# A change to a kernel

A Trainium2 kernel in Tile. Each change is traced through the code before it is run; then its result is given, and at the end why.

## The inputs

From the reference program:

~~~python
kernel_name = 'mk_gps_d1_gnn_r16_01db31'
~~~

The reference program's inputs, by name, type and shape:

~~~text
x: float32 [3125, 256]
src: int32 [53125]
dst: int32 [53125]
edge_weight: float32 [53125]
L0_gnn_W: float32 [256, 256]
L0_gnn_b: float32 [256]
L0_mix_Wq: float32 [256, 256]
L0_mix_Wk: float32 [256, 256]
L0_mix_Wv: float32 [256, 256]
L0_mix_Wm: float32 [256, 256]
L0_mix_W1: float32 [512, 512]
L0_mix_W2: float32 [512, 256]
L0_mix_g1: float32 [256]
L0_mix_b1: float32 [256]
L0_mix_g2: float32 [256]
L0_mix_b2: float32 [256]
L0_ffn_gate_w: float32 [256, 16]
L0_ffn_gate_b: float32 [16]
L0_ffn_w1: float32 [16, 256, 512]
L0_ffn_w2: float32 [16, 256, 512]
L0_ffn_w3: float32 [16, 512, 256]
~~~

## The kernel

This version passes the check below. Parts that the changes do not touch are left out, as marked.

~~~python
from contextlib import ExitStack, nullcontext
import concourse.bass as bass
import concourse.tile as tile
from concourse import mybir
from concourse._compat import with_exitstack
from concourse.masks import make_identity
F32 = mybir.dt.float32
BF16 = mybir.dt.bfloat16
I32 = mybir.dt.int32
AF = mybir.ActivationFunctionType
ALU = mybir.AluOpType
AX = mybir.AxisListType
PSUM = bass.MemoryType.PSUM
DRAM = bass.MemoryType.DRAM
N = 3125
C = 256
E = 53125
P = 128
V = 125
NT = N // V
H = 8
D = C // H
NE = 16
F = 512
LANES = 128
NU = (2 * N + NE * (LANES - 1)) // LANES
PAIRS = NU // 2
NL = 2 * PAIRS + NE
PAIR_STEPS = (0, 20, PAIRS)
ODD_STEPS = (0, 5, 9, NE)
EARLY = 6
EARLY_TILES = 15
XW = C + 2
EJ = E // V
GN = 5
NG = N // GN
GC = NG // V
WIN = 128
PARTS = ((0, 4), (4, 8), (8, 16), (16, NT))
RND = 12582912.0
ATT_EPS = 1e-6
# ... lines 42 to 49 stand in the diff
def tile_gps_layer(ctx: ExitStack, tc: tile.TileContext, a: dict, out: bass.AP):
    nc = tc.nc
    const = ctx.enter_context(tc.tile_pool(name="const", bufs=1))
    small = ctx.enter_context(tc.tile_pool(name="small", bufs=4))
    dram = ctx.enter_context(tc.tile_pool(name="dram", bufs=1, space=DRAM))
    xn_d = dram.tile([N, XW], F32, name="xn_d")
    y_d = dram.tile([NT * P, C], F32, name="y_d")
    first_d = dram.tile([NG, 1], I32, name="first_d")
    adj_d = [dram.tile([P, 25, t1 - t0, P], F32, name=f"adj_d{i}") for i, (t0, t1) in enumerate(PARTS)]
    def row_bcast(src, n, name, pool=const):
        t = pool.tile([P, n], F32, name=name)
        nc.gpsimd.dma_start(t, bass.AP(tensor=src.tensor, offset=src.offset, ap=[[0, P], [1, n]]))
        return t
    def rsqrt(var, n):
        v = small.tile([P, 13], F32, name="rs_v")[:, :n]
        hv = small.tile([P, 13], F32, name="rs_h")[:, :n]
        bits = small.tile([P, 13], I32, name="rs_b")[:, :n]
# ... lines 67 to 70 left out
        nc.vector.tensor_scalar(bits, v.bitcast(I32), 1, None, op0=ALU.logical_shift_right)
        nc.vector.tensor_scalar(y.bitcast(I32), bits, -1.0, float(0x5F3759DF), op0=ALU.mult, op1=ALU.add)
        for _ in range(3):
# ... lines 74 to 81 left out
    def rounded(to, src, by, shift):
        nc.vector.tensor_scalar(to, src, 1.0 / by, -shift / by, op0=ALU.mult, op1=ALU.add)
        nc.vector.tensor_scalar(to, to, RND, RND, op0=ALU.add, op1=ALU.subtract)
    def placed(node, pool, shape, name):
        hi = pool.tile(shape, F32, name=f"{name}_a")
        rounded(hi, node, 125.0, 62.0)
        r = pool.tile(shape, F32, name=f"{name}_r")
        nc.vector.scalar_tensor_tensor(r, hi, -125.0, node, op0=ALU.mult, op1=ALU.add)
        t = pool.tile(shape, F32, name=f"{name}_t")
        rounded(t, r, 5.0, 2.0)
        nc.vector.scalar_tensor_tensor(r, t, -5.0, r, op0=ALU.mult, op1=ALU.add)
        row = pool.tile(shape, F32, name=f"{name}_p")
        nc.vector.scalar_tensor_tensor(row, r, 25.0, hi, op0=ALU.mult, op1=ALU.add)
        return t, r, row
    ident = const.tile([128, 128], F32, name="ident")
    make_identity(nc, ident)
    x_all = const.tile([P, NT, C], F32, name="x_all")
    iota_p = const.tile([128, P], F32, name="iota_p")
    nc.gpsimd.iota(iota_p, pattern=[[1, P]], base=0, channel_multiplier=0, allow_small_or_imprecise_dtypes=True)
    ones = const.tile([P, P], F32, name="ones")
    nc.gpsimd.memset(ones, 1.0)
    before = const.tile([V, V], F32, name="before")
    nc.gpsimd.affine_select(out=before, in_=ones[:V, :V], pattern=[[1, V]], compare_op=ALU.is_gt, fill=0.0,
                            base=0, channel_multiplier=-1)
    half_w = ExitStack()
    w_mix = half_w.enter_context(tc.tile_pool(name="w_mix", bufs=1, side="right"))
    work = half_w.enter_context(tc.tile_pool(name="work", bufs=3, side="right"))
    keys = w_mix.tile([128, 25, 13, 2, 2], BF16, name="keys")
    wgts = w_mix.tile([128, 25, 13, 3, 2], BF16, name="wgts")
    iota_2 = const.tile([128, P, 2], BF16, name="iota_2")
    nc.gpsimd.tensor_copy(iota_2, iota_p[:, :, None].to_broadcast([128, P, 2]))
    loops = const.tile([1, 1], I32, name="loops")
    logits = const.tile([P, NT, NE], F32, name="logits")
    mv_g = const.tile([P, NT, 2], F32, name="mv_g")
    n_more = const.tile([1, 3], I32, name="n_more")
    first = ExitStack()
    w_first = first.enter_context(tc.tile_pool(name="w_first", bufs=1))
# ... lines 119 to 140 stand in the diff
        if t == 19:
            nc.sync.dma_start(out[N:, :].rearrange("(p r) (k c) -> p (r k) c", r=2, k=2),
                              ones[:, None, :].to_broadcast([LANES, 4, P]))
    g1 = const.tile([128, 2], F32, name="g1")
    nc.gpsimd.dma_start(g1, a["g1"])
    b1 = const.tile([128, 2], F32, name="b1")
    nc.gpsimd.dma_start(b1, a["b1"])
    g2 = row_bcast(a["g2"], C, "g2", w_mix)
    gate_b = row_bcast(a["gate_b"], NE, "gate_b")
    gate_w = const.tile([128, 2, NE], F32, name="gate_w")
    nc.gpsimd.dma_start(gate_w, a["gate_w"].rearrange("(k p) e -> p k e", p=128))
    cb = w_mix.tile([P, C], F32, name="cb")
    nc.gpsimd.tensor_tensor(cb, b2, gnn_b, op=ALU.add)
    xnT = w_mix.tile([128, 2, NT * P], F32, name="xnT")
# ... lines 155 to 161 stand in the diff
    def bank_a(of=4 * P):
        return adj_ps.tile([128, 512], F32, name="pa")[:, :of].rearrange("p (i e) -> p i e", e=of // 4)
    kv = ExitStack()
    kv_ps = kv.enter_context(tc.tile_pool(name="kv_ps", bufs=1, space=PSUM))
    prep_pool = ExitStack()
    prep = prep_pool.enter_context(tc.tile_pool(name="prep", bufs=1))
    def windows():
        thr = prep.tile([V, GC], F32, name="thr")
        nc.gpsimd.iota(thr, pattern=[[GN * V, GC]], base=0, channel_multiplier=GN,
                       allow_small_or_imprecise_dtypes=True)
        heads = prep.tile([V, V], F32, name="heads")
        d0 = prep.tile([V, 1], F32, name="d0")
        nc.vector.tensor_copy(d0, dst_0)
        ins = nc.vector.tensor_scalar(heads, ident[:V, :V], d0, None, op0=ALU.mult)
        def busy(n):
            pd = bank_a()
            for i in range(n):
                nc.tensor.matmul(pd[:, i % 4, :], lhsT=ones, rhs=ones, start=True, stop=True)
# ... lines 180 to 186 stand in the diff
        shape = [V, GC, V]
        nc.vector.tensor_tensor(cmp_h, ph[:, None, :].to_broadcast(shape), thr[:, :, None].to_broadcast(shape),
                                op=ALU.is_lt)
        nc.vector.tensor_reduce(row_f, cmp_h, AX.X, ALU.add)
        nc.vector.tensor_scalar(row_f, row_f, -1.0, 0.0, op0=ALU.add, op1=ALU.max)
        row_i = prep.tile([V, GC], I32, name="row_i")
        nc.vector.tensor_copy(row_i, row_f)
        rows = prep.tile([V, GC, EJ], I32, name="rows")
        dst_v = a["dst"].rearrange("(p j) -> p j", p=V)
        for i in range(GC):
            nc.gpsimd.indirect_dma_start(out=rows[:, i, :], out_offset=None, in_=dst_v,
                                         in_offset=bass.IndirectOffsetOnAxis(ap=row_i[:, i : i + 1], axis=0))
        yield
        start_f = prep.tile([V, GC], F32, name="start_f")
        start_i = prep.tile([V, GC], I32, name="start_i")
        win = prep.tile([V, GC, WIN, 3], I32, name="win")
        for i in range(GC):
            at = slice(i, i + 1)
            cmp_r = prep.tile([V, EJ], BF16, name="cmp_r", bufs=2)
            nc.vector.tensor_tensor(cmp_r, rows[:, i, :], thr[:, at].to_broadcast([V, EJ]), op=ALU.is_lt)
            nc.vector.tensor_reduce(start_f[:, at], cmp_r, AX.X, ALU.add)
            nc.vector.scalar_tensor_tensor(start_f[:, at], row_f[:, at], float(EJ), start_f[:, at], op0=ALU.mult,
                                           op1=ALU.add)
            nc.vector.tensor_scalar(start_f[:, at], start_f[:, at], float(E - WIN), None, op0=ALU.min)
            nc.vector.tensor_copy(start_i[:, at], start_f[:, at])
            nc.gpsimd.indirect_dma_start(out=win[:, i, :, :].rearrange("p e w -> p (e w)"), out_offset=None,
                                         in_=a["edges"][:, :],
                                         in_offset=bass.IndirectOffsetOnAxis(ap=start_i[:, at], axis=0))
            if i < GC - 1:
                yield
        nc.sync.dma_start(first_d.rearrange("(i r) o -> r (i o)", r=V), start_i)
        yield
        shape = [V, GC, WIN]
        src_f = prep.tile(shape, F32, name="src_f")
        nc.vector.tensor_copy(src_f, win[:, :, :, 0])
        tile_s, _, row_s = placed(src_f, prep, shape, "src")
        yield
        dd = prep.tile(shape, F32, name="dd")
        nc.vector.tensor_tensor(dd, win[:, :, :, 1], thr[:, :, None].to_broadcast(shape), op=ALU.subtract)
        ok = prep.tile(shape, F32, name="ok")
        nc.vector.tensor_scalar(ok, dd, 0.0, None, op0=ALU.is_ge)
        nc.vector.scalar_tensor_tensor(ok, dd, float(GN - 1), ok, op0=ALU.is_le, op1=ALU.mult)
        key = prep.tile(shape, F32, name="key")
        nc.vector.scalar_tensor_tensor(key, tile_s, float(GN), dd, op0=ALU.mult, op1=ALU.add)
# ... lines 231 to 236 left out
        yield
        turned = prep.tile([128, 3, 25, 26], F32, name="turned")
        nc.gpsimd.memset(turned[:, :, :, 25:], 0.0)
        for h, of in enumerate((key, row_s, wgt)):
            for i0, n in ((0, 4), (4, 1)):
                pk = bank_a().rearrange("p i e -> p (i e)")
                for i in range(n):
                    nc.tensor.transpose(pk[:, i * V : (i + 1) * V], of[:, i0 + i, :], ident[:V, :V])
                nc.scalar.copy(turned[:, h, 5 * i0 : 5 * (i0 + n), :25],
# ... lines 246 to 249 left out
        for i in range(3):
            part = wgts.rearrange("p a b h j -> p (a b) h j")[:, :, i, :]
            nc.gpsimd.tensor_copy(part, pairs[:, 2])
            if i < 2:
                nc.gpsimd.tensor_tensor(pairs[:, 2], pairs[:, 2], part, op=ALU.subtract)
# ... lines 255 to 257 left out
        nc.vector.tensor_scalar(missed, pt, float(E), float(EJ), op0=ALU.is_lt, op1=ALU.mult)
        nc.vector.tensor_copy(loops, missed)
    def adjacency(part, ai, t, n, to):
        one = hot.tile([128, 2, 2, P, 2], BF16, name="one", bufs=4)
        wone = hot.tile([128, 2, 3, P, 2], BF16, name="wone")
        if t + 1 < NT:
            ql, w = keys[:, ai, t // 2 : t // 2 + 2], wgts[:, ai, t // 2 : t // 2 + 2]
            shape = [128, 4, P, 2]
            nc.vector.tensor_tensor(one.rearrange("p b h e j -> p (b h) e j"),
                                    iota_2[:, None, :, :].to_broadcast(shape),
                                    ql.rearrange("p b h j -> p (b h) j")[:, :, None, :].to_broadcast(shape),
                                    op=ALU.is_equal)
            shape = [128, 2, 3, P, 2]
            nc.vector.tensor_tensor(wone, one[:, :, 1:2, :, :].to_broadcast(shape),
                                    w[:, :, :, None, :].to_broadcast(shape), op=ALU.mult)
        else:
            for j in range(min(n, 2)):
                ql, w = keys[:, ai + j : ai + n : 2, t // 2, :, 0], wgts[:, ai + j : ai + n : 2, t // 2, :, 0]
                b = ql.shape[1]
                shape = [128, b, 2, P]
                nc.vector.tensor_tensor(one[:, :b, :, :, j], iota_p[:, None, None, :].to_broadcast(shape),
                                        ql[:, :, :, None].to_broadcast(shape), op=ALU.is_equal)
                shape = [128, b, 3, P]
                nc.vector.tensor_tensor(wone[:, :b, :, :, j], one[:, :b, 1:2, :, j].to_broadcast(shape),
                                        w[:, :, :, None].to_broadcast(shape), op=ALU.mult)
        pa = bank_a()
        for j in range(n):
            for i in range(3):
# ... lines 286 to 293 stand in the diff
            for t in range(t0, t1 - 3, 4):
                todo.append((part, ai, t, 4,
                             lambda d, ai=ai, t=t - t0: d[:, ai, t : t + 4, :]))
        if (t1 - t0) % 4:
            for ai in range(0, 25, 4):
                n = min(4, 25 - ai)
                todo.append((part, ai, t1 - 1, n,
# ... lines 301 to 307 stand in the diff
    less = w_mix.tile([P, NT], F32, name="less")
    v_ring = [w_mix.tile([P, 2, 129], F32, name=f"v_sb{i}") for i in range(3)]
    for v_sb in v_ring:
        nc.vector.memset(v_sb[:, :, 128:129], 1.0)
    ready = {}
    def deviations(t0, t1):
        ready[t0] = rsqrt(mv[:, t0:t1, 1], t1 - t0)
        nc.vector.tensor_scalar(by[:, t0:t1], ready[t0], 1.0, None, op0=ALU.add)
        nc.vector.scalar_tensor_tensor(less[:, t0:t1], mv[:, t0:t1, 0], -1.0, ready[t0], op0=ALU.mult, op1=ALU.mult)
    def moments(t0, t1):
        for i in range(t0, t1):
            stats(mv[:, i, :], x_all[:, i, :])
        for batch in BATCHES:
            if batch[1] == t1:
                deviations(*batch)
    pieces = windows()
    with tc.issue_after(next(pieces).ins):
        moments(*BATCHES[0])
    def normed(t):
        nonlocal rstd, r0
        for t0, t1 in BATCHES:
            if t == t0:
                rstd, r0 = ready.pop(t0), t0
        xn = work.tile([P, C], F32, name="xn", bufs=4)
        ins = nc.vector.tensor_scalar(xn, x_all[:, t, :], mv[:, t, 0:1], rstd[:, t - r0 : t - r0 + 1],
                                      op0=ALU.subtract, op1=ALU.mult)
        with tc.issue_after(ins.ins):
            for _ in range(LISTS.get(t, 0)):
                next(pieces, None)
            if t in AHEAD:
                moments(*AHEAD[t])
        ptr = a_ps.tile([128, 2, P], F32, name="tok", bufs=3)
        for k in range(2):
            nc.tensor.transpose(ptr[:, k, :], xn[:, k * 128 : (k + 1) * 128], ident)
        nc.scalar.copy(xnT[:, :, t * P : (t + 1) * P], ptr)
    def projected(t):
        cols = slice(t * P, (t + 1) * P)
        pyk = a_ps.tile([P, 2 * C], F32, name="big")
        pv = a_ps.tile([P, C], F32, name="tok", bufs=3)
        for k in range(2):
            nc.tensor.matmul(pyk, lhsT=xnT[:, k, cols], rhs=wcat[:, k, : 2 * C], start=(k == 0), stop=(k == 1))
        for k in range(2):
            last = nc.tensor.matmul(pv, lhsT=xnT[:, k, cols], rhs=wcat[:, k, 2 * C :], start=(k == 0), stop=(k == 1))
        ek = work.tile([P, C], F32, name="ek", bufs=2)
        nc.scalar.activation(ek, pyk[:, C:], AF.Exp)
        k_sb = work.tile([P, C], F32, name="k_sb")
        nc.scalar.activation(k_sb, pyk[:, C:], AF.Relu)
        nc.vector.scalar_tensor_tensor(k_sb, ek, 1.0, k_sb, op0=ALU.min, op1=ALU.add)
        v_sb = v_ring[t % 3]
        v_copy = nc.scalar.activation(v_sb[:, :, :128], pv.rearrange("p (c v) -> p c v", c=2), AF.Copy, scale=1.0 / N)
        nc.scalar.copy(y_all[:, t, :], pyk[:, :C])
        stored = nc.sync.dma_start(y_d[t * P : (t + 1) * P, :], y_all[:, t, :])
        with tc.issue_after(stored.ins):
            load_later(t)
        with tc.issue_after(v_copy.ins):
            nc.scalar.activation(x_all[:, t, :], x_all[:, t, :], AF.Identity, scale=by[:, t : t + 1],
                                 bias=less[:, t : t + 1])
        return last, k_sb, v_sb
    def summed(t, k_sb, v_sb):
# ... lines 367 to 372 stand in the diff
    for t in range(NT):
        if t == HOT:
            for _ in pieces:
                pass
            prep_pool.close()
# ... lines 378 to 456 stand in the diff
        rows = nbr.tile([P, NT - PARTS[-1][0], P], F32, name="nbr")[:, : t1 - t0, :]
        flat = adj_d[part].rearrange("q a t l -> (q a t l)")[t * size : t * size + P * (t1 - t0) * P]
        nc.sync.dma_start(rows, flat.rearrange("(p t l) -> p t l", p=P, l=P))
        return rows
    def messages(part, t, n, alone=False):
        t0, t1 = PARTS[part]
        if alone:
            pb = bank_a(2 * C)[:P].rearrange("p (a b) c -> p a (b c)", a=2)
        else:
            pb = b_ps.tile([P, 2, C], F32, name="pb")
        for i in range(n):
            rows = neighbours(part, t + i)
            for k in range(t0, t1):
                nc.tensor.matmul(pb[:, i, :], lhsT=rows[:, k - t0, :], rhs=y_all[:, k, :],
# ... lines 471 to 498 stand in the diff
            cols = slice(i * P, (i + 1) * P)
            pw = a_ps.tile([P, C], F32, name="tok", bufs=3)
            for k in range(2):
                nc.tensor.matmul(pw, lhsT=qT[:, k, cols], rhs=kvw[:, k, :], start=(k == 0), stop=(k == 1))
            stats(mv[:, i, :], pw)
            nc.scalar.copy(mw[:, i, :], pw)
            yield
        rstd = rsqrt(mv[:, :nt, 1], nt)
        mT = mix.tile([128, 2, GROUP * P], F32, name="mT", bufs=1)
        for i in range(nt):
            nc.vector.tensor_scalar(mw[:, i, :], mw[:, i, :], mv[:, i, 0:1], rstd[:, i : i + 1],
                                    op0=ALU.subtract, op1=ALU.mult)
            ptr = a_ps.tile([128, 2, P], F32, name="tok", bufs=3)
            for k in range(2):
                nc.tensor.transpose(ptr[:, k, :], mw[:, i, k * 128 : (k + 1) * 128], ident)
            for k in range(2):
                nc.scalar.activation(mT[:, k, i * P : (i + 1) * P], ptr[:, k, :], AF.Identity,
                                     bias=b1[:, k : k + 1], scale=g1[:, k : k + 1])
            yield
        hT = mix.tile([128, 4, GROUP * P], F32, name="hT", bufs=1)
        for j in range(4):
            ph = a_ps.tile([128, 512], F32, name="big")
            for k in range(4):
                rhs = xnT[:, k, c0 : c0 + w] if k < 2 else mT[:, k - 2, :w]
                nc.tensor.matmul(ph[:, :w], lhsT=w1[:, k, j * 128 : (j + 1) * 128], rhs=rhs,
# ... lines 524 to 529 stand in the diff
            po = a_ps.tile([P, C], F32, name="tok", bufs=3)
            for j in range(4):
                nc.tensor.matmul(po, lhsT=hT[:, j, i * P : (i + 1) * P], rhs=w2[:, j, :],
                                 start=(j == 0), stop=(j == 3))
            stats(mv2[:, i, :], po)
            nc.vector.scalar_tensor_tensor(hw[:, i, :], po, mv2[:, i, 0:1], g2, op0=ALU.subtract, op1=ALU.mult)
            if i < nt - 1:
                yield
        rstd = rsqrt(mv2[:, :nt, 1], nt)
        for i in range(nt):
# ... lines 540 to 560 stand in the diff
    half_w.close()
    ps.close()
    e_ps = ctx.enter_context(tc.tile_pool(name="e_ps", bufs=2, space=PSUM))
    def bank(name, bufs=2):
        return e_ps.tile([128, 2, 2 * LANES], F32, name=name, bufs=bufs)
    def bank_out():
        return bank("po", 3)
    def bank_turn():
        return bank("ptr", 1)
    def last_messages(t):
        part = len(PARTS) - 1
        t0, t1 = PARTS[part]
        rows = neighbours(part, t)
        pg = bank_out()[:, 0, :]
        for k in range(t0, t1):
            last = nc.tensor.matmul(pg, lhsT=rows[:, k - t0, :], rhs=y_all[:, k, :], start=(k == t0),
                                    stop=(k == t1 - 1))
        nc.vector.tensor_tensor(x_all[:, t, :], x_all[:, t, :], pg, op=ALU.add)
        stats(mv_g[:, t, :], x_all[:, t, :])
        nc.scalar.dma_start(out[t * V : (t + 1) * V, :], x_all[:V, t, :])
        return last
    route = ctx.enter_context(tc.tile_pool(name="route", bufs=1, side="right"))
    ew = ctx.enter_context(tc.tile_pool(name="ew", bufs=3, side="right"))
    ex = ctx.enter_context(tc.tile_pool(name="ex", bufs=2, side="right"))
    steps = ctx.enter_context(tc.tile_pool(name="steps", bufs=2, side="right"))
# ... lines 586 to 596 left out
    number = route.tile([V, NT, 2], I32, name="number")
    nc.gpsimd.iota(number, pattern=[[2 * V, NT], [1, 2]], base=1, channel_multiplier=2)
    part_i = route.tile([V, 2, NT, 2], I32, name="part_i")
# ... lines 600 to 604 left out
    nc.gpsimd.iota(spare, pattern=[[0, NL // 2], [LANES, 2]], base=N, channel_multiplier=1,
# ... lines 606 to 610 left out
    done = route.tile([V, NE], F32, name="done")
    MOST = 10
    def gate(t0, n, rows):
        rstd = rsqrt(mv_g[:, t0 : t0 + n, 1], n)
        for t in range(t0, t0 + n):
            xn = rows[:, t - t0, :C]
            nc.vector.tensor_scalar(xn, x_all[:, t, :], mv_g[:, t, 0:1], rstd[:, t - t0 : t - t0 + 1],
                                    op0=ALU.subtract, op1=ALU.mult)
            ptr = bank("ph0")[:, :, :P]
            for k in range(2):
                nc.tensor.transpose(ptr[:, k, :], xn[:, k * 128 : (k + 1) * 128], ident)
            xT = steps.tile([128, 2, P], F32, name="xT")
            nc.scalar.copy(xT, ptr)
# ... lines 624 to 627 left out
    def routing(t0, n, rows):
        tiles = slice(t0, t0 + n)
# ... lines 630 to 633 left out
        def over_e(t):
            return t[:, :, None].to_broadcast(full)
        def over_t(t):
            return t[:, None, :].to_broadcast(full)
        prb, tmp, m = step("prb", NE), step("tmp", NE), step("m")
        nc.vector.tensor_reduce(m, logits[:V, tiles, :], AX.X, ALU.max)
        nc.vector.tensor_tensor(prb, logits[:V, tiles, :], over_e(m), op=ALU.subtract)
        nc.scalar.activation(prb, prb, AF.Exp)
        yield
        nc.vector.tensor_reduce(m, prb, AX.X, ALU.add)
        nc.vector.reciprocal(m, m)
# ... lines 645 to 647 left out
        for i in range(2):
            nc.vector.tensor_reduce(val[:, :, i], prb, AX.X, ALU.max)
            nc.vector.tensor_tensor(tmp, prb, over_e(val[:, :, i]), op=ALU.is_equal)
            nc.vector.tensor_tensor(tmp, tmp, over_t(rev), op=ALU.mult)
            nc.vector.tensor_reduce(r, tmp, AX.X, ALU.max)
            nc.vector.tensor_tensor(hot[:, tiles, i, :], over_t(rev), over_e(r), op=ALU.is_equal)
            if i == 0:
                nc.vector.scalar_tensor_tensor(prb, hot[:, tiles, 0, :], -2.0, prb, op0=ALU.mult, op1=ALU.add)
            yield
        nc.vector.tensor_tensor(m, val[:, :, 0], val[:, :, 1], op=ALU.add)
        nc.vector.reciprocal(m, m)
        nc.vector.tensor_tensor(rows[:V, :, C:], val, m[:, :, None].to_broadcast([V, n, 2]), op=ALU.mult)
        for i in range(0, n, 5):
            k = min(5, n - i)
            nc.gpsimd.dma_start(xn_d.rearrange("(t p) c -> p t c", p=V)[:, t0 + i : t0 + i + k, :],
                                rows[:V, i : i + k, :])
        one = step("one", NE, dt=BF16)
        nc.vector.tensor_tensor(one, hot[:, tiles, 0, :], hot[:, tiles, 1, :], op=ALU.add)
        for i in range(n):
            nc.vector.tensor_tensor(seen[:, t0 + i + 1, :], seen[:, t0 + i, :], one[:, i, :], op=ALU.add)
        yield
        rank = bank("ph1").rearrange("p k r -> p (k r)")[:V, : n * NE].rearrange("p (t e) -> p t e", e=NE)
        nc.tensor.matmul(rank, lhsT=before_h, rhs=one, start=True, stop=False)
        nc.tensor.matmul(rank, lhsT=ones_h, rhs=seen[:, tiles, :], start=False, stop=True)
        yield
        mine = step("mine", 2, NE)
        nc.vector.tensor_tensor(mine, hot[:, tiles], rank[:, :, None, :].to_broadcast(both), op=ALU.mult)
        at = step("at", 2)
        nc.vector.tensor_reduce(at, mine, AX.X, ALU.add)
        at_i, up_i = step("at_i", 2, dt=I32), step("up_i", 2, dt=I32)
        nc.vector.tensor_copy(at_i, at)
        nc.vector.tensor_scalar(up_i, at_i, 7, None, op0=ALU.logical_shift_right)
        nc.vector.tensor_copy(ahead[:, tiles, :], up_i)
        lane = step("lane", 2, dt=BF16)
        nc.vector.scalar_tensor_tensor(lane, ahead[:, tiles, :], float(-LANES), at, op0=ALU.mult, op1=ALU.add)
        yield
        shape = [V, n, LANES, 2]
        nc.vector.tensor_tensor(lanes[:, tiles], iota_2[:V, None, :, :].to_broadcast(shape),
                                lane[:, :, None, :].to_broadcast(shape), op=ALU.is_equal)
    def counts(nt):
        total = bank("ph1")[:V, 0, :NE]
        nc.tensor.matmul(total, lhsT=ones_h, rhs=seen[:, nt, :], start=True, stop=True)
# ... lines 690 to 694 left out
    def experts_of(eid, ends, b0, n, name):
        shape = [1, n, NE]
        past = route.tile(shape, F32, name=f"past_{name}")
        nc.vector.tensor_tensor(past, b_id[:, :n, None].to_broadcast(shape), ends[0:1, None, :].to_broadcast(shape),
                                op=ALU.is_ge)
        ended = route.tile([1, n], F32, name=f"ended_{name}")
        nc.vector.tensor_reduce(ended, past, AX.X, ALU.add)
        nc.vector.tensor_scalar(eid[:, b0 : b0 + n], ended, float(NE - 1), None, op0=ALU.min)
    def own(packed, nt, bits):
        shape = [V, NT * 2, NE]
        n = nt * 2
        picked = route.tile(shape, F32, name="picked")[:, :n, :]
        shape = [V, n, NE]
        nc.vector.tensor_tensor(picked, hot.rearrange("p t i e -> p (t i) e")[:, :n, :],
                                packed[:, None, :].to_broadcast(shape), op=ALU.mult)
        mine_f = route.tile([V, NT * 2], F32, name="mine_f")[:, :n]
        nc.vector.tensor_reduce(mine_f, picked, AX.X, ALU.add)
        mine = route.tile([V, NT * 2], I32, name="mine_i")[:, :n]
        nc.vector.tensor_copy(mine, mine_f)
        kept = route.tile([V, 4, NT * 2], I32, name="kept")[:, : len(bits), :n]
        at = 0
        for i, b in enumerate(bits):
# ... lines 717 to 722 left out
    def lists(col, nt, nl, name):
        places = bank("ph1").rearrange("p k r -> p (k r)")[:LANES, : 2 * nl].rearrange("p (h l) -> p h l", h=2)
        at_once = 5
        for t0 in range(0, nt, at_once):
            tiles = slice(t0, t0 + at_once)
            shape = [V, at_once, nl, 2]
            at_u = steps.tile([V, at_once, NL, 2], BF16, name="at_u", bufs=1)[:, :, :nl, :]
            nc.vector.tensor_tensor(at_u, iota_2[:V, None, :nl, :].to_broadcast(shape),
                                    col[:, tiles, None, :].to_broadcast(shape), op=ALU.is_equal)
            numb = steps.tile([V, 2, at_once, NL, 2], BF16, name="numb", bufs=3)[:, :, :, :nl, :]
            for h in range(2):
                nc.vector.tensor_tensor(numb[:, h], at_u, parts[:, h, tiles, None, :].to_broadcast(shape), op=ALU.mult)
            yield
            for t in range(at_once):
                for i in range(2):
                    nc.tensor.matmul(places, lhsT=lanes[:, t0 + t, :, i], rhs=numb[:, :, t, :, i],
                                     start=(t0 + t + i == 0), stop=(t0 + t == nt - 1 and i == 1))
        from_i = route.tile([LANES, nl], I32, name=f"from_{name}")
        to_i = route.tile([LANES, nl], I32, name=f"to_{name}")
        which = route.tile([LANES, 2, nl], F32, name=f"which_{name}")
        low = route.tile([LANES, nl], F32, name=f"low_{name}")
        nc.scalar.copy(low, places[:, 1, :])
        got = route.tile([LANES, nl], F32, name=f"got_{name}")
        nc.vector.tensor_tensor(got, places[:, 0, :], low, op=ALU.add)
        got_i = route.tile([LANES, nl], I32, name=f"got_i_{name}")
# ... lines 748 to 750 left out
        nc.vector.scalar_tensor_tensor(empty, got, 0.0, spare.rearrange("p u r -> p (u r)")[:, :nl],
                                       op0=ALU.is_equal, op1=ALU.mult)
        nc.vector.tensor_tensor(to_i, from_i, empty, op=ALU.add)
        bit_i = route.tile([LANES, nl], I32, name=f"bit_{name}")
# ... lines 755 to 760 left out
    class Block:
# ... lines 762 to 764 left out
        def rows(self):
            self.xb = ex.tile([LANES, 2, XW], F32, name="xb", bufs=4)
            for r in range(self.n):
                at = self.of[0][:, self.u + r : self.u + r + 1]
                tc.keep_in_program_order(nc.gpsimd.indirect_dma_start(
                    out=self.xb[:, r, :], out_offset=None, in_=self.given,
                    in_offset=bass.IndirectOffsetOnAxis(ap=at, axis=0)))
        def weights(self, queue, behind):
            with tc.issue_after(behind.ins) if behind is not None else nullcontext():
                e = queue.value_load(self.eid, min_val=0, max_val=NE - 1)
            self.wt = ew.tile([128, 3, 2 * F], F32, name="wt")
            return queue.dma_start(self.wt, a["w123"][bass.ds(e, 1)].rearrange("o p (w f) -> p (o w) f", w=3))
        def turn(self):
            n, u = self.n, self.u
            ptr = bank_turn()
            for k in range(2):
                for r in range(n):
                    nc.tensor.transpose(ptr[:, k, r * LANES : (r + 1) * LANES],
                                        self.xb[:, r, k * 128 : (k + 1) * 128], ident)
            self.xT = ex.tile([128, 2, 2 * LANES], F32, name="xTb")
            nc.scalar.copy(self.xT[:, :, : n * LANES], ptr[:, :, : n * LANES])
        def up(self, half):
            w = self.n * LANES
            pre = []
            for i in range(2):
                p = bank(f"ph{i}")
                for m in range(2):
                    at = (2 * half + m) * 128
# ... lines 793 to 795 left out
                pre.append(p[:, :, :w])
            if half == 0:
                self.hid = ex.tile([128, 4, 2 * LANES], F32, name="hid")
            hid = self.hid[:, 2 * half : 2 * half + 2, :w]
# ... lines 800 to 802 left out
        def down(self):
            n, u = self.n, self.u
            with tc.issue_after(self.units.ins):
# ... lines 806 to 813 left out
            for r in range(n):
# ... lines 815 to 819 left out
                made.append(nc.gpsimd.indirect_dma_start(
                    out=out[:, :], out_offset=bass.IndirectOffsetOnAxis(ap=at, axis=0),
                    in_=yb[:, r, :], in_offset=None, compute_op=ALU.add))
            for one in made[1:]:
                tc.declare_no_dep(one.ins, made[0].ins, reason="rows of one expert")
            for add in made:
                for one in added:
                    tc.add_manual_dep(add.ins, one.ins.name, SYNC, reason="rows of another expert")
            added[:] = made
            return last
    def experts(blocks, n, have_rows=0, have_weights=0):
        loaded = None
        def fetch_rows(b):
            if have_rows <= b < n:
                blocks[b].rows()
# ... lines 835 to 842 left out
        for b in range(n):
# ... lines 844 to 853 left out
            yield last
# ... lines 855 to 857 left out
            yield last
        blocks[n - 1].down()
    def early_blocks():
        ends = sums[:, 0, :, 0, 8:]
        full_i = route.tile([V, NE], I32, name="full_i")
# ... lines 863 to 867 left out
        nc.vector.tensor_tensor(start, ends[:, 4, :], ends[:, 0, :], op=ALU.subtract)
        eid = route.tile([1, EARLY], I32, name="eid_e")
        experts_of(eid, ends[:, 4, :], 0, EARLY, "e")
        yield
        nc.vector.tensor_scalar(done, start, -1.0, float(EARLY), op0=ALU.mult, op1=ALU.add)
        nc.vector.scalar_tensor_tensor(done, done, 0.0, ends[:, 0, :], op0=ALU.max, op1=ALU.min)
        packed = route.tile([V, NE], F32, name="packed_e")
        nc.vector.scalar_tensor_tensor(packed, start, 8.0, done, op0=ALU.mult, op1=ALU.add)
# ... lines 876 to 878 left out
        yield
        behind = blocks[1].weights(nc.gpsimd, behind)
        ahead_f = ahead[:, :EARLY_TILES].rearrange("p t i -> p (t i)")
        has = route.tile([V, EARLY_TILES * 2], F32, name="has_e")
        nc.vector.scalar_tensor_tensor(has, done_o, 2.0, ahead_f, op0=ALU.mult, op1=ALU.is_gt)
        at = route.tile([V, EARLY_TILES * 2], F32, name="at_e")
        nc.vector.scalar_tensor_tensor(at, start_o, 2.0, ahead_f, op0=ALU.mult, op1=ALU.add)
        nc.vector.scalar_tensor_tensor(at, at, 1.0, has, op0=ALU.add, op1=ALU.mult)
        col = route.tile([V, EARLY_TILES, 2], BF16, name="col_e")
        nc.vector.tensor_scalar(col.rearrange("p t i -> p (t i)"), at, -1.0, None, op0=ALU.add)
        of = yield from lists(col, EARLY_TILES, 2 * EARLY, "e")
# ... lines 890 to 892 left out
        for block in blocks[:2]:
            block.rows()
# ... lines 895 to 900 left out
    for t in range(NT):
        last = last_messages(t)
        with tc.issue_after(last.ins):
            for _ in range(2):
                if under_way and next(under_way[0], "end") == "end":
                    under_way.pop(0)
        if t in gates:
            t0, n = gates[t]
            if t0 in (0, 8, 15):
                rows, r0 = steps.tile([P, MOST, XW], F32, name="rows"), t0
            gate(t0, n, rows[:, t0 - r0 :, :])
        if t in routes:
            t0, n = routes[t]
            under_way.append(routing(t0, n, rows[:, :n, :]))
# ... lines 915 to 926 left out
    t0, n = late
    late = routing(t0, n, rows[:, :n, :])
    for _ in range(4):
        next(late)
    with until(2):
        for _ in late:
# ... lines 933 to 954 left out
    nc.vector.scalar_tensor_tensor(packed, packed, 8.0, done, op0=ALU.mult, op1=ALU.add)
# ... lines 956 to 989 left out
    for _ in sure:
# ... lines 991 to 1000 left out
def kernel(**inputs):
# ... lines 1002 to 1010 left out
    edges = [given.pop("src"), given["dst"], given.pop("edge_weight").view(np.int32)]
# ... lines 1012 to 1027 left out
    rows = r.results[0]["out"][:N]
    return rows.reshape(NT, 5, 25, C).transpose(2, 0, 1, 3).reshape(N, C)
~~~

## The check

Each version is built for the chip and then run in the instruction-level simulator with its race detector on. The run must end, and the outputs must be finite and agree with the reference within bounds. A version can fail by a data race, a semaphore race, a deadlock, NaN or inf, wrong values, a read of memory that it has not written, or a refusal by the build. The simulator fills memory that was never written with NaN and refuses most reads of bytes that still belong to an earlier tile. Tile gives a tile its slot at its first write; tiles of one tag take their slots in the order in which the code first writes them, while other ready work may be reordered; a deadlock over slots is found when the kernel is built. The race detector takes semaphore waits and drains, with what follows from them, as order. Queue order serves between TensorE's matmuls and transposes, except in the row-tile case below; on another engine it does not order a compute instruction's write after an earlier compute instruction's read, whatever the distance. It also counts as data races, when nothing orders them, two engines on one PSUM bank and 32-partition quadrant, reads included; two matmuls from different row tiles of one tiling mode into one bank and quadrant; and two Pool instructions in which different Q7 cores both read or both write the same 16 partitions, the cores being counted from each operand's start partition. A wait on an engine's compute instruction covers its earlier compute instructions. Most reads of SBUF or PSUM bytes last written under another tensor's name are refused, padding included.

## Change 1, to the kernel above

~~~diff
--- before.py
+++ after.py
@@ -42,8 +42,8 @@
 LN_EPS = 1e-5
 LOADS = ((0, 2), (2, 5), (5, 10), (10, 15), (15, 20), (20, 25))
 BATCHES = ((0, 2), (2, 5), (5, 12), (12, 25))
-LISTS = {1: 1, 4: 1, 5: 2, 6: 2, 13: 1, 14: 1, 15: 1}
-AHEAD = {1: (2, 5), 2: (5, 9), 3: (9, 12), 7: (12, 16), 8: (16, 19), 9: (19, 22), 10: (22, 25)}
+LISTS = {1: 1, 6: 1, 7: 2, 8: 2, 13: 1, 14: 1, 15: 1}
+AHEAD = {1: (2, 5), 2: (5, 9), 3: (9, 12), 4: (12, 15), 6: (15, 17), 9: (17, 21), 10: (21, 25)}
 HOT = 17
 GROUP = 4
 @with_exitstack
@@ -119,22 +119,23 @@
     dst_0 = w_mix.tile([V, 1], I32, name="dst_0")
     b2 = row_bcast(a["b2"], C, "b2", w_mix)
     gnn_b = row_bcast(a["gnn_b"], C, "gnn_b", w_mix)
-    def load_x(t0, t1):
-        return nc.sync.dma_start(x_all[:, t0:t1, :], a["x"][:, t0:t1, :])
+    def load_x(queue, t0, t1):
+        return queue.dma_start(x_all[:, t0:t1, :], a["x"][:, t0:t1, :])
     wcat = w_mix.tile([128, 2, 3 * C], F32, name="wcat")
-    load_x(*LOADS[0])
+    load_x(nc.sync, *LOADS[0])
     nc.scalar.dma_start(dst_0, a["dst"].rearrange("(p j) -> p j", p=V)[:, 0:1])
     for i, name in enumerate(("gnn_WT", "Wk", "Wv")):
         nc.scalar.dma_start(wcat[:, :, i * C : (i + 1) * C], a[name].rearrange("(k p) o -> p k o", p=128))
     for batch in LOADS[1:3]:
-        load_x(*batch)
+        load_x(nc.sync, *batch)
+    load_x(nc.scalar, *LOADS[3])
     wq = w_mix.tile([128, 2, C], F32, name="wq")
     wm = w_mix.tile([128, 2, C], F32, name="wm")
     w1 = w_mix.tile([128, 4, F], F32, name="w1")
     w2 = w_mix.tile([128, 4, C], F32, name="w2")
     def load_later(t):
-        if t in (0, 1, 3):
-            load_x(*LOADS[{0: 3, 1: 4, 3: 5}[t]])
+        if t in (0, 1):
+            load_x(nc.sync, *LOADS[4 + t])
         if t in (11, 13, 15, 17):
             w, name = ((wm, "Wm"), (wq, "Wq"), (w1, "W1"), (w2, "W2"))[(t - 11) // 2]
             nc.sync.dma_start(w, a[name].rearrange("(k p) o -> p k o", p=128))
@@ -155,7 +156,11 @@
     y_all = w_first.tile([P, NT, C], F32, name="y_all")
     kvw = w_mix.tile([128, 2, C], F32, name="kvw")
     ksum = w_mix.tile([128, 2, 128], F32, name="ksum")
-    kv_bd = w_mix.tile([128, C], F32, name="kv_bd")
+    kv_bd = w_mix.tile([128, 2, 128], F32, name="kv_bd")
+    same_head = w_mix.tile([128, 128], F32, name="same_head")
+    nc.gpsimd.memset(same_head, 0.0)
+    for h in range(4):
+        nc.gpsimd.memset(same_head[h * D : (h + 1) * D, h * D : (h + 1) * D], 1.0)
     ps = ExitStack()
     adj_ps = ps.enter_context(tc.tile_pool(name="adj_ps", bufs=2, space=PSUM))
     a_ps = ps.enter_context(tc.tile_pool(name="a_ps", bufs=2, space=PSUM))
@@ -180,7 +185,6 @@
         busy(16)
         ph = bank_a()[:V, 0, :V]
         nc.tensor.matmul(ph, lhsT=ones[:V, :V], rhs=heads, start=True, stop=True)
-        busy(10)
         yield ins
         cmp_h = prep.tile([V, GC, V], F32, name="cmp_h")
         row_f = prep.tile([V, GC], F32, name="row_f")
@@ -286,8 +290,9 @@
                 nc.tensor.matmul(pa[:, j, :], lhsT=one[:, j // 2, 0, :, j % 2], rhs=wone[:, j // 2, i, :, j % 2],
                                  start=(i == 0), stop=(i == 2))
         rows = hot.tile([128, 4, P], F32, name="adj")
-        nc.scalar.copy(rows[:, :n, :], pa[:, :n, :])
+        copied = nc.scalar.copy(rows[:, :n, :], pa[:, :n, :])
         nc.sync.dma_start(to(adj_d[part]), rows[:, :n, :])
+        return copied
     todo = []
     for part, (t0, t1) in enumerate(PARTS):
         for ai in range(25):
@@ -301,7 +306,8 @@
                              lambda d, ai=ai, n=n, t=t1 - 1 - t0: d[:, ai : ai + n, t, :]))
     def adjacencies(n):
         for _ in range(min(n, len(todo))):
-            adjacency(*todo.pop(0))
+            copied = adjacency(*todo.pop(0))
+        return copied
     pkv = kv_ps.tile([128, 2, 129], F32, name="pkv")
     mv = w_mix.tile([P, NT, 2], F32, name="mv")
     by = w_mix.tile([P, NT], F32, name="by")
@@ -367,6 +373,32 @@
         for c in range(2):
             nc.tensor.matmul(pkv[:, c, :], lhsT=k_sb[:V, c * 128 : (c + 1) * 128], rhs=v_sb[:V, c, :],
                              start=(t == 0 and c == 0), stop=(t == NT - 1), skip_group_check=True)
+    groups = ((4, 4, 0), (4, 23, 5), (4, 23, 7), (4, 23, 7), (3, 23, 7), (3, 23, 7), (3, 23, 2))
+    asked_for = []
+    def asked(t0, nt):
+        w = nt * P
+        c0 = t0 * P
+        qT = mix.tile([128, 2, GROUP * P], F32, name="qT")
+        asked_for.append(qT)
+        for c in range(2):
+            pq = a_ps.tile([128, 512], F32, name="big")
+            for k in range(2):
+                nc.tensor.matmul(pq[:, :w], lhsT=wq[:, k, c * 128 : (c + 1) * 128], rhs=xnT[:, k, c0 : c0 + w],
+                                 start=(k == 0), stop=(k == 1))
+            eq = mix.tile([128, GROUP * P], F32, name="eq")
+            nc.scalar.activation(eq[:, :w], pq[:, :w], AF.Exp)
+            nc.scalar.activation(qT[:, c, :w], pq[:, :w], AF.Relu)
+            nc.vector.scalar_tensor_tensor(qT[:, c, :w], eq[:, :w], 1.0, qT[:, c, :w], op0=ALU.min, op1=ALU.add)
+            yield
+        for c in range(2):
+            pz = a_ps.tile([128, 512], F32, name="big")
+            nc.tensor.matmul(pz[:, :w], lhsT=ksum[:, c, :], rhs=qT[:, c, :w], start=True, stop=True)
+            z = mix.tile([128, GROUP * P], F32, name="eq")
+            nc.scalar.activation(z[:, :w], pz[:, :w], AF.Copy, bias=ATT_EPS / N, scale=1.0 / N)
+            nc.vector.reciprocal(z[:, :w], z[:, :w])
+            nc.vector.tensor_tensor(qT[:, c, :w], qT[:, c, :w], z[:, :w], op=ALU.mult)
+            yield
+    queries = [asked(sum(g[0] for g in groups[:i]), g[0]) for i, g in enumerate(groups)]
     rstd, r0 = None, 0
     kept = None
     normed(0)
@@ -378,79 +410,83 @@
             nbr = first.enter_context(tc.tile_pool(name="nbr", bufs=3))
             half = ExitStack()
             hot = half.enter_context(tc.tile_pool(name="hot", bufs=3))
+            mix = half.enter_context(tc.tile_pool(name="mix", bufs=2))
         if t + 1 < NT:
             normed(t + 1)
         if t >= HOT:
             adjacencies(1 if t == HOT else 2)
         last, *taken_on = projected(t)
+        if t in (22, 23):
+            next(queries[0])
         if kept is not None:
             with tc.issue_after(last.ins):
                 summed(t - 1, *kept)
         kept = taken_on
     summed(NT - 1, *kept)
-    nc.gpsimd.memset(kv_bd, 0.0)
-    nc.gpsimd.memset(ksum, 0.0)
-    for c in range(2):
-        for h in range(4):
-            r = slice(h * D, (h + 1) * D)
-            nc.vector.tensor_copy(kv_bd[r, c * 128 + h * D : c * 128 + (h + 1) * D], pkv[r, c, r])
-            nc.scalar.copy(ksum[r, c, r], pkv[r, c, 128:129].to_broadcast([D, D]))
+    shape = [128, 2, 128]
+    nc.vector.tensor_tensor(ksum, same_head[:, None, :].to_broadcast(shape), pkv[:, :, 128:129].to_broadcast(shape),
+                            op=ALU.mult)
+    nc.vector.tensor_tensor(kv_bd, same_head[:, None, :].to_broadcast(shape), pkv[:, :, :128], op=ALU.mult)
+    for _ in range(2):
+        next(queries[0])
     ptr = a_ps.tile([128, 2, 128], F32, name="tok", bufs=3)
     for c in range(2):
-        nc.tensor.transpose(ptr[:, c, :], kv_bd[:, c * 128 : (c + 1) * 128], ident)
+        nc.tensor.transpose(ptr[:, c, :], kv_bd[:, c, :], ident)
     kvT = work.tile([128, 2, 128], F32, name="msgT", bufs=1)
     nc.scalar.copy(kvT, ptr)
     for c in range(2):
         pw = a_ps.tile([P, C], F32, name="tok", bufs=3)
         nc.tensor.matmul(pw, lhsT=kvT[:, c, :], rhs=wm[:, c, :], start=True, stop=True)
         nc.scalar.copy(kvw[:, c, :], pw)
+    for _ in range(2):
+        next(queries[1])
     loop = ExitStack()
     sel = loop.enter_context(tc.tile_pool(name="sel", bufs=1))
     at_f = const.tile([V, 1], F32, name="at_f")
     nc.gpsimd.iota(at_f, pattern=[[0, 1]], base=0, channel_multiplier=1, allow_small_or_imprecise_dtypes=True)
     n_loops = nc.values_load(loops[0:1, 0:1], min_val=0, max_val=EJ)
-    with tc.For_i(0, n_loops, 1) as it:
-        r = sel.tile([V, 3], I32, name="r")
-        nc.sync.dma_start(r, a["edges"][bass.ds(it * V, V), :])
-        dst_f = sel.tile([V, 1], F32, name="l_dst")
-        nc.vector.tensor_copy(dst_f, r[:, 1:2])
-        grp = sel.tile([V, 1], F32, name="l_grp")
-        rounded(grp, dst_f, 5.0, 2.0)
-        grp_i = sel.tile([V, 1], I32, name="l_grp_i")
-        nc.vector.tensor_copy(grp_i, grp)
-        at_i = sel.tile([V, 1], I32, name="l_at")
-        nc.gpsimd.indirect_dma_start(out=at_i, out_offset=None, in_=first_d[:, :],
-                                     in_offset=bass.IndirectOffsetOnAxis(ap=grp_i[:, 0:1], axis=0))
-        past = sel.tile([V, 1], F32, name="l_past")
-        nc.vector.tensor_tensor(past, at_f, at_i, op=ALU.subtract)
-        nc.vector.tensor_scalar(at_f, at_f, float(V), None, op0=ALU.add)
-        took = sel.tile([V, 1], F32, name="l_took")
-        nc.vector.tensor_scalar(took, past, 0.0, None, op0=ALU.is_ge)
-        nc.vector.scalar_tensor_tensor(took, past, float(WIN), took, op0=ALU.is_lt, op1=ALU.mult)
-        nc.vector.tensor_scalar(took, took, -1.0, 1.0, op0=ALU.mult, op1=ALU.add)
-        nc.vector.tensor_tensor(took, took, r.bitcast(F32)[:, 2:3], op=ALU.mult)
-        t_d, _, p_d = placed(dst_f, sel, [V, 1], "ld")
-        nc.vector.scalar_tensor_tensor(t_d, t_d, float(P), p_d, op0=ALU.mult, op1=ALU.add)
-        row_d = sel.tile([V, 1], I32, name="l_row")
-        nc.vector.tensor_copy(row_d, t_d)
-        g = sel.tile([V, C], F32, name="l_g")
-        nc.gpsimd.indirect_dma_start(out=g, out_offset=None, in_=y_d[:, :],
-                                     in_offset=bass.IndirectOffsetOnAxis(ap=row_d[:, 0:1], axis=0))
-        src1 = sel.tile([V, 1], F32, name="l_src")
-        nc.vector.tensor_copy(src1, r[:, 0:1])
-        t_s, _, p_s = placed(src1, sel, [V, 1], "ls")
-        nc.vector.scalar_tensor_tensor(p_s, t_s, 1000.0, p_s, op0=ALU.mult, op1=ALU.add)
-        for t in range(NT):
-            one = sel.tile([V, P], F32, name="l_one")
-            nc.vector.tensor_scalar(one, iota_p[:V, :], p_s, took, op0=ALU.is_equal, op1=ALU.mult)
-            pg = a_ps.tile([P, C], F32, name="tok", bufs=3)
-            nc.tensor.matmul(pg, lhsT=one, rhs=g, start=True, stop=True)
-            nc.vector.tensor_tensor(x_all[:, t, :], x_all[:, t, :], pg, op=ALU.add)
-            nc.vector.tensor_scalar(p_s, p_s, -1000.0, None, op0=ALU.add)
+    with tc.If(n_loops > 0):
+        with tc.For_i(0, n_loops, 1) as it:
+            r = sel.tile([V, 3], I32, name="r")
+            nc.sync.dma_start(r, a["edges"][bass.ds(it * V, V), :])
+            dst_f = sel.tile([V, 1], F32, name="l_dst")
+            nc.vector.tensor_copy(dst_f, r[:, 1:2])
+            grp = sel.tile([V, 1], F32, name="l_grp")
+            rounded(grp, dst_f, 5.0, 2.0)
+            grp_i = sel.tile([V, 1], I32, name="l_grp_i")
+            nc.vector.tensor_copy(grp_i, grp)
+            at_i = sel.tile([V, 1], I32, name="l_at")
+            nc.gpsimd.indirect_dma_start(out=at_i, out_offset=None, in_=first_d[:, :],
+                                         in_offset=bass.IndirectOffsetOnAxis(ap=grp_i[:, 0:1], axis=0))
+            past = sel.tile([V, 1], F32, name="l_past")
+            nc.vector.tensor_tensor(past, at_f, at_i, op=ALU.subtract)
+            nc.vector.tensor_scalar(at_f, at_f, float(V), None, op0=ALU.add)
+            took = sel.tile([V, 1], F32, name="l_took")
+            nc.vector.tensor_scalar(took, past, 0.0, None, op0=ALU.is_ge)
+            nc.vector.scalar_tensor_tensor(took, past, float(WIN), took, op0=ALU.is_lt, op1=ALU.mult)
+            nc.vector.tensor_scalar(took, took, -1.0, 1.0, op0=ALU.mult, op1=ALU.add)
+            nc.vector.tensor_tensor(took, took, r.bitcast(F32)[:, 2:3], op=ALU.mult)
+            t_d, _, p_d = placed(dst_f, sel, [V, 1], "ld")
+            nc.vector.scalar_tensor_tensor(t_d, t_d, float(P), p_d, op0=ALU.mult, op1=ALU.add)
+            row_d = sel.tile([V, 1], I32, name="l_row")
+            nc.vector.tensor_copy(row_d, t_d)
+            g = sel.tile([V, C], F32, name="l_g")
+            nc.gpsimd.indirect_dma_start(out=g, out_offset=None, in_=y_d[:, :],
+                                         in_offset=bass.IndirectOffsetOnAxis(ap=row_d[:, 0:1], axis=0))
+            src1 = sel.tile([V, 1], F32, name="l_src")
+            nc.vector.tensor_copy(src1, r[:, 0:1])
+            t_s, _, p_s = placed(src1, sel, [V, 1], "ls")
+            nc.vector.scalar_tensor_tensor(p_s, t_s, 1000.0, p_s, op0=ALU.mult, op1=ALU.add)
+            for t in range(NT):
+                one = sel.tile([V, P], F32, name="l_one")
+                nc.vector.tensor_scalar(one, iota_p[:V, :], p_s, took, op0=ALU.is_equal, op1=ALU.mult)
+                pg = a_ps.tile([P, C], F32, name="tok", bufs=3)
+                nc.tensor.matmul(pg, lhsT=one, rhs=g, start=True, stop=True)
+                nc.vector.tensor_tensor(x_all[:, t, :], x_all[:, t, :], pg, op=ALU.add)
+                nc.vector.tensor_scalar(p_s, p_s, -1000.0, None, op0=ALU.add)
     loop.close()
     kv.close()
     b_ps = ps.enter_context(tc.tile_pool(name="b_ps", bufs=1, space=PSUM))
-    mix = half.enter_context(tc.tile_pool(name="mix", bufs=2))
     def neighbours(part, t):
         t0, t1 = PARTS[part]
         size = 125 * (t1 - t0) * P
@@ -471,28 +507,9 @@
                                  start=(k == t0 and i == 0), stop=(k == t1 - 1), skip_group_check=True)
         nc.vector.tensor_tensor(x_all[:, t : t + n, :], x_all[:, t : t + n, :], pb[:, :n, :], op=ALU.add)
     early = [(part, t, min(2, NT - t)) for part in range(len(PARTS) - 1) for t in range(0, NT, 2)]
-    def mixer(t0, nt):
+    def mixer(t0, nt, qT, following):
         w = nt * P
         c0 = t0 * P
-        qT = mix.tile([128, 2, GROUP * P], F32, name="qT")
-        for c in range(2):
-            pq = a_ps.tile([128, 512], F32, name="big")
-            for k in range(2):
-                nc.tensor.matmul(pq[:, :w], lhsT=wq[:, k, c * 128 : (c + 1) * 128], rhs=xnT[:, k, c0 : c0 + w],
-                                 start=(k == 0), stop=(k == 1))
-            eq = mix.tile([128, GROUP * P], F32, name="eq")
-            nc.scalar.activation(eq[:, :w], pq[:, :w], AF.Exp)
-            nc.scalar.activation(qT[:, c, :w], pq[:, :w], AF.Relu)
-            nc.vector.scalar_tensor_tensor(qT[:, c, :w], eq[:, :w], 1.0, qT[:, c, :w], op0=ALU.min, op1=ALU.add)
-            yield
-        for c in range(2):
-            pz = a_ps.tile([128, 512], F32, name="big")
-            nc.tensor.matmul(pz[:, :w], lhsT=ksum[:, c, :], rhs=qT[:, c, :w], start=True, stop=True)
-            z = mix.tile([128, GROUP * P], F32, name="eq")
-            nc.scalar.activation(z[:, :w], pz[:, :w], AF.Copy, bias=ATT_EPS / N, scale=1.0 / N)
-            nc.vector.reciprocal(z[:, :w], z[:, :w])
-            nc.vector.tensor_tensor(qT[:, c, :w], qT[:, c, :w], z[:, :w], op=ALU.mult)
-            yield
         mv = small.tile([P, GROUP, 2], F32, name="mv_m")
         mw = mix.tile([P, GROUP, C], F32, name="mw")
         for i in range(nt):
@@ -524,6 +541,8 @@
                                  start=(k == 0), stop=(k == 3))
             nc.scalar.activation(hT[:, j, :w], ph[:, :w], AF.Relu)
             yield
+            if next(following, "end") != "end":
+                yield
         mv2 = small.tile([P, GROUP, 2], F32, name="mv_m2")
         hw = mix.tile([P, GROUP, C], F32, name="mw")
         for i in range(nt):
@@ -540,21 +559,26 @@
             xt = x_all[:, t0 + i, :]
             nc.vector.scalar_tensor_tensor(xt, hw[:, i, :], rstd[:, i : i + 1], xt, op0=ALU.mult, op1=ALU.add)
     t = 0
-    for nt, n_adj, n_early in ((4, 10, 0), (4, 22, 6), (4, 22, 7), (4, 22, 7), (3, 22, 6), (3, 22, 7), (3, 22, 2)):
-        pieces = 3 * nt + 8
-        if t in (8, 12):
-            for k in range(0, 12) if t == 8 else range(12, NT):
-                nc.gpsimd.tensor_tensor(x_all[:, k, :], x_all[:, k, :], cb, op=ALU.add)
+    biased = 0
+    for g, (nt, n_adj, n_early) in enumerate(groups):
+        following = queries[g + 1] if g + 1 < len(groups) else iter(())
+        pieces = 3 * nt + 3 + (0, 2, 4)[min(g + 1, len(groups) - 1 - g, 2) if g else 1]
         i = 0
-        for p, _ in enumerate(mixer(t, nt)):
+        for p, _ in enumerate(mixer(t, nt, asked_for[g], following)):
             while i < n_adj and i * pieces < (p + 1) * n_adj:
-                adjacencies(1)
+                copied = adjacencies(1)
                 i += 1
+                if g > 1 and biased < NT:
+                    with tc.issue_after(copied.ins):
+                        nc.gpsimd.tensor_tensor(x_all[:, biased, :], x_all[:, biased, :], cb, op=ALU.add)
+                    biased += 1
                 if i * n_early // n_adj > (i - 1) * n_early // n_adj:
                     messages(*early.pop(0))
-        adjacencies(n_adj - i)
+        if i < n_adj:
+            adjacencies(n_adj - i)
         t += nt
-    adjacencies(len(todo))
+    if todo:
+        adjacencies(len(todo))
     for i, m in enumerate(early):
         messages(*m, alone=i % 3 > 0)
     half.close()
~~~

### Trace

1. The hunks, in order.
- `LISTS`, `AHEAD`: trips at which `windows()` pieces and `moments` are traced.
- `load_x` takes a queue; `LOADS[3]` moves up front on `nc.scalar`; `load_later` loads `LOADS[4 + t]` at t=0,1.
- `kv_bd` becomes [128,2,128]; new `same_head`, five Pool memsets.
- `busy(10)` removed (tag `pa`).
- `adjacency`, `adjacencies` return `copied`.
- New generator `asked` (tags `qT`, `eq`, PSUM `big`).
- `mix` opens at t==HOT; `queries[0]` stepped at t=22,23; `ksum`, `kv_bd` built by two VectorE multiplies from `pkv`; the loop is wrapped in `tc.If`.
- `mixer` takes `qT`, `following`.
- New group counts; `cb` adds per tile under `issue_after`.

2. Is `ready[t0]` filled in time? `deviations` fires when t1 is 2, 5, 12, 25. (2,5) is traced in `normed(1)`, (9,12) in `normed(3)`, (21,25) in `normed(10)`; the pops are at t=2, 5, 12. `AHEAD` covers 2..25 without a gap. Are the x loads traced before the `stats` reads? Tiles 0 to 14 load up front. `normed(t+1)` precedes `projected(t)`. `LOADS[4]` (15..20) comes in `projected(0)`, first read in `normed(6)`; `LOADS[5]` (20..25) in `projected(1)`, first read in `normed(9)`. All writes come first. `LISTS` sums to 9 before and after, in unchanged piece order, and t==HOT drains the rest.

3. The memsets: `nc.gpsimd.memset(same_head, 0.0)` starts at partition 0, so partitions 16k..16k+15 fall to core k. Then `nc.gpsimd.memset(same_head[h * D : (h + 1) * D, h * D : (h + 1) * D], 1.0)`. h=0: start 0, cores 0,1 on partitions 0..31, the same cores as before. h=1: start 32; counted from the start, cores 0,1 write partitions 32..63, which cores 2,3 wrote in the zero fill. h=3: cores 0,1 on 96..127, earlier cores 6,7. The Trainium skill, "GPSIMD Engine Reference", warns that consecutive Pool instructions are no barrier between cores and that a semaphore wait is needed.

4. What orders them? Each diagonal memset overwrites bytes of the zero fill, columns h*32..h*32+31 of the same tile. That is a write-after-write overlap which Tile tracks, and a semaphore wait on the zero fill results from it. The four diagonal memsets touch disjoint partitions: 0..31, 32..63, 64..95, 96..127, so no 16-partition group is shared among them. h=1 and h=2 both use cores 0,1 but on different partitions, which the rule does not name. Start partitions 0/32/64/96 are quadrant starts; the operand is SBUF, legal for Pool. The pair (fill, diagonal) is ordered by that tracked overlap. The next Pool neighbour, `iota(thr)`, writes another tile from partition 0.

5. `ksum` and `kv_bd`. Each multiply has one SBUF input and one PSUM input, which the Trainium skill, "PSUM — Partial Sum Buffer", allows (at most one tensor input from PSUM). `pkv` is [128,2,129] fp32, 1032 bytes, one bank; `summed` writes all 128 partitions and all 129 columns for both c. Off-diagonal values are finite, so times 0 gives 0. `ksum[p,c,j] = same_head[p,j]*pkv[p,c,128]` equals the old block broadcast; `kv_bd[:, c, :]` equals the old `kv_bd[:, c*128:(c+1)*128]`. Both readers are on VectorE, so the old VectorE/ScalarE pair on that bank is gone. Both tiles are written whole, so the dropped memsets leave nothing unwritten.

6. `queries[0]`, t0=0, w=512. Steps 1,2 at t=22,23 read `wq` (loaded in `load_later(13)`) and `xnT[:, :, 0:512]`. `mix` exists from t=17, and the generator body first runs at t=22. Steps 3,4 follow the `ksum` write. The normalised `qT` is complete at the fourth yield. `queries[1]` (t0=4) takes two steps after `kvw`, and two more in `mixer` g=0, j=0,1; j=2,3 return "end". For g=1, `following` is `queries[2]`: four steps at j=0..3, appending `asked_for[2]` before g=2. Last: `queries[6]`, t0=22, nt=3, columns 2816..3200 = NT*P. g=6 gets `iter(())`.

7. Slots. `qT` has 2: qT0, qT1 are live across the `If`. qT2 is first written in g=1's `hT` loop; qT0's last read is g=0's `pw` matmuls, earlier. qT(g+1) always follows the release of qT(g-1). `eq` and `z` are each read within their step. Tag `big`, 2 slots: `pq` at t=22 follows `pyk`, whose readers are traced inside `projected`; `ph` then `pq` alternate likewise. No tile waits on a later instruction. The `If` body uses `sel` and `tok`, and all `tok` tiles before it have their readers traced.

8. `todo` length: parts (0,4), (4,8): 25 each; (8,16): 50; (16,25): t=16,20 gives 50, plus 7 for the remainder; 157. The t loop takes 1+7*2=15, leaving 142. New groups: 4+6*23=142 (old: 10+132=142). Any short fall per group is made up by `adjacencies(n_adj - i)`, so `todo` is never empty at a call and `copied` is bound.

9. `pieces` against yields. Yields: nt + nt + 4 + extra + (nt-1) = 3nt+3+extra. g=0: index min(1,6,1)=1, extra 2. g=1..4: index 2, extra 4. g=5: min(6,1,2)=1, gives 2 though 4 extra yields occur: 14 pieces, 16 yields, so the adjacencies finish early. g=6: 0, 12 yields. Each group reaches i==n_adj inside the loop.

10. Do `messages` read written `adj_d`? `early` holds 13 per part, 39; groups pop 35. After g=0, 19 adjacencies are done. g=1: first pop when i*5//23 turns 1, i=5, total 24; part 0 has 25 entries, ai=0..24, so ai=24 is not yet written. The message is (0, t=0, n=2). `neighbours` reads flat from t*size, size=125*4*128, layout q,a,t,l; one q spans 25*4*128, so tile t covers q=5t..5t+4 over all a, plus 3 further rows. That read includes a=24.

11. Checking the count. t=17 gives 1; t=18..24 give 7*2=14; 15. g=0 gives 4: 19. In g=1, `adjacencies(1)` runs, then `i += 1`; 4*5//23=0, 5*5//23=1, so the pop comes at total 24. The passing code: 15+10=25, first pop at i=4, total 29, part 0 complete. In the new order rows q=0..9 at a=24 of `adj_d[0]` are read by `nc.sync.dma_start(rows, flat...)` before the 25th adjacency is traced. `to` is `d[:, ai, t : t + 4, :]`, so only entry ai=24 writes them. The later write becomes a write-after-read, ordered behind the read on every schedule. The line that sets `t0, t1` for `todo` is printed, and `todo.pop(0)` is in order; the count rests on printed lines.

12. Later parts: part 1 completes at 50; message 14 comes in g=3 (5+7=12, then second pop, i=7, total 19+46+7=72). Part 2 completes at 100; message 27 is g=5's first, total 111+4. Both are safe. Remaining part-0 pops in g=1 are at i=10 onward, total 29.

13. The `cb` adds: g=2 gives 23, g=3 two more, 25 in all, each a tracked read-modify-write of `x_all[:, biased, :]`, commuting with the other adds. `mix` now coexists with `work` and `sel`; the total cannot be formed, as `small` pool shapes are partly left out; `prep` is closed by then.

14. Ranking. A space refusal is possible but unsupported. The Pool pair closes on the tracked overlap. The certain fault is the first `messages(0, 0, 2)` reading `adj_d[0][:, 24]` unwritten. The DMA either is refused as an unwritten read or carries NaN into `rows`, the matmul and `x_all` tiles 0,1. The forecast is failure at that read, NaN being the alternative form.

Verdict before the run: it reads memory that it has not written, or goes out of bounds (chance of passing: 4 in 100).

### Result

The version produced NaN or inf.

~~~text
NonfiniteError: adj_d0_66 has 2560 nan elements, 3.90625%
~~~

## Trying a fix

Steps 10 and 11 found it: `adj_d0_66` is `adj_d[0]`, and the 2560 NaNs are q=0..4 at a=24, 5*4*128 elements, of the 128*4*128 = 65536 that `messages(0, 0, 2)` reads first: 3.90625%. `groups` must put 25 adjacencies before that pop.

~~~diff
--- before.py
+++ after.py
@@ -374,5 +374,5 @@
             nc.tensor.matmul(pkv[:, c, :], lhsT=k_sb[:V, c * 128 : (c + 1) * 128], rhs=v_sb[:V, c, :],
                              start=(t == 0 and c == 0), stop=(t == NT - 1), skip_group_check=True)
-    groups = ((4, 4, 0), (4, 23, 5), (4, 23, 7), (4, 23, 7), (3, 23, 7), (3, 23, 7), (3, 23, 2))
+    groups = ((4, 5, 0), (4, 22, 5), (4, 23, 7), (4, 23, 7), (3, 23, 7), (3, 23, 7), (3, 23, 2))
     asked_for = []
     def asked(t0, nt):
~~~

Group 0 now ends at 15 + 5 = 20 adjacencies, and 4*5//22 is 0 while 5*5//22 is 1, so the first message follows the 25th. The sum stays 142, group 1 still ends at 42, and the pops into parts 1 and 2 keep their margins. No tile or space changes. What remains is a fault hidden behind the NaN, such as a race over the `same_head` memsets or a wrong value; a pass is likelier. Chance of passing: 88 in 100.

The patched version passed the check.

The run confirms that group 0's extra adjacency closes the read of `adj_d[0]`; the patched version was not run on a chip. The patch cures the fault and gives up only one adjacency's place, moved from group 1 to group 0. Another place to mend is `n_early` of `(4, 23, 5)`: with 4, the first pop falls at i=6, total 25, untested. No run tested the change's other hunks alone.

## Why change 1 failed

The deciding rule comes from the code: a read of `adj_d[part]` must be traced after the adjacencies of that part that write the rows read, since a write traced later is only ordered behind the read. Before the change the first group took 10, so 15+10=25 completed part 0 before any message was popped.

A chip would be harmed too: stale DRAM bytes would stand in for those adjacency rows in tiles 0 and 1 (not run).

The trace in hindsight. Steps 10 and 11 decided it. Step 14 ranked failure at the unwritten read first and NaN as the alternative form; the run reported NaN. Step 12 holds: 5+7=12 pops end g=2, so message 13 is g=3's first pop and message 14, the first of part 1, its second, at total 72; message 27 is g=5's first pop, at i=4, total 115. Step 9 misquotes the index for g=0: it is the `1` after `else`, not a `min`; the 2 extra pieces it gives are the same. The build went through, settling the space doubt of step 13, which rested on left-out shapes. The patched version keeps the `same_head` memsets of steps 3 and 4 and passed.

To carry over. When a change alters the per-group counts that pace `adjacencies` against `messages`, total the adjacencies traced at the first pop of each part and compare it with that part's last entry in `todo`. An unchanged grand total (142) does not show that each part is complete before its first read.
